# A change to a kernel

A Trainium2 kernel in Tile for eight cores. Each change is traced through the code before it is run; then its result is given, and at the end why.

## The reference

~~~python
import numpy as np
import jax
import jax.numpy as jnp
def _softmax(x, axis=-1):
    return jax.nn.softmax(x, axis=axis)
def _gelu(x):
    return jax.nn.gelu(x, approximate=True)
def _silu(x):
    return jax.nn.silu(x)
def _sigmoid(x):
    return jax.nn.sigmoid(x)
def _layernorm(x, axis=-1, eps=1e-05):
    m = jnp.mean(x, axis=axis, keepdims=True)
    v = jnp.var(x, axis=axis, keepdims=True)
    return (x - m) / jnp.sqrt(v + eps)
def _scatter_add(tgt, idx, src, axis=0):
    return tgt.at[idx].add(src)
def _segment_sum(src, seg, n):
    return jax.ops.segment_sum(src, seg, n)
kernel_name = 'mk_seq_preln_d1_jaxref_r8_322291'
def setup_float32(seed: int=0):
    np.random.seed(seed)
    _w = jnp.asarray
    def _L0_attn_setup():
        import jax, jax.numpy as jnp
        import numpy as np
        D_MODEL = 128
        NUM_HEADS = 16
        D_K = D_MODEL // NUM_HEADS
        MAX_LEN = 128
        BATCH = 8
        SEQ = 128
        key = jax.random.key(0)
        ks = jax.random.split(key, 12)
        s = 0.02
        inp = {'x': jax.random.normal(ks[0], (BATCH, SEQ, D_MODEL), dtype=jnp.float32), 'Wq': jax.random.normal(ks[1], (D_MODEL, D_MODEL), dtype=jnp.float32) * s, 'bq': jnp.zeros((D_MODEL,), dtype=jnp.float32), 'Wk': jax.random.normal(ks[2], (D_MODEL, D_MODEL), dtype=jnp.float32) * s, 'bk': jnp.zeros((D_MODEL,), dtype=jnp.float32), 'Wv': jax.random.normal(ks[3], (D_MODEL, D_MODEL), dtype=jnp.float32) * s, 'bv': jnp.zeros((D_MODEL,), dtype=jnp.float32), 'Wo': jax.random.normal(ks[4], (D_MODEL, D_MODEL), dtype=jnp.float32) * s, 'bo': jnp.zeros((D_MODEL,), dtype=jnp.float32), 'relative_k': jax.random.normal(ks[5], (2 * MAX_LEN - 1, D_K), dtype=jnp.float32), 'relative_v': jax.random.normal(ks[6], (2 * MAX_LEN - 1, D_K), dtype=jnp.float32)}
        return inp
    _L0_attn_in = _L0_attn_setup()
    def _L0_ffn_setup():
        import jax, jax.numpy as jnp
        import numpy as np
        TOP_K = 2
        def gelu(x):
            return jax.nn.gelu(x, approximate=False)
        key = jax.random.key(0)
        ks = jax.random.split(key, 6)
        B, L, D, H, E, S = (4, 256, 128, 256, 8, 2)
        sd = 0.02
        return {'x': jax.random.normal(ks[0], (B, L, D), dtype=jnp.float32), 'router_w': jax.random.normal(ks[1], (D, E), dtype=jnp.float32) * sd, 'router_b': jnp.zeros((E,), dtype=jnp.float32), 'w1': jax.random.normal(ks[2], (E, D, H), dtype=jnp.float32) * sd, 'b1': jnp.zeros((E, H), dtype=jnp.float32), 'w2': jax.random.normal(ks[3], (E, H, D), dtype=jnp.float32) * sd, 'b2': jnp.zeros((E, D), dtype=jnp.float32), 'sw1': jax.random.normal(ks[4], (S, D, H), dtype=jnp.float32) * sd, 'sb1': jnp.zeros((S, H), dtype=jnp.float32), 'sw2': jax.random.normal(ks[5], (S, H, D), dtype=jnp.float32) * sd, 'sb2': jnp.zeros((S, D), dtype=jnp.float32)}
    _L0_ffn_in = _L0_ffn_setup()
    _d = {'L0_attn_x': _L0_attn_in['x'], 'L0_attn_Wq': _L0_attn_in['Wq'], 'L0_attn_bq': _L0_attn_in['bq'], 'L0_attn_Wk': _L0_attn_in['Wk'], 'L0_attn_bk': _L0_attn_in['bk'], 'L0_attn_Wv': _L0_attn_in['Wv'], 'L0_attn_bv': _L0_attn_in['bv'], 'L0_attn_Wo': _L0_attn_in['Wo'], 'L0_attn_bo': _L0_attn_in['bo'], 'L0_attn_relative_k': _L0_attn_in['relative_k'], 'L0_attn_relative_v': _L0_attn_in['relative_v'], 'L0_ffn_router_w': _L0_ffn_in['router_w'], 'L0_ffn_router_b': _L0_ffn_in['router_b'], 'L0_ffn_w1': _L0_ffn_in['w1'], 'L0_ffn_b1': _L0_ffn_in['b1'], 'L0_ffn_w2': _L0_ffn_in['w2'], 'L0_ffn_b2': _L0_ffn_in['b2'], 'L0_ffn_sw1': _L0_ffn_in['sw1'], 'L0_ffn_sb1': _L0_ffn_in['sb1'], 'L0_ffn_sw2': _L0_ffn_in['sw2'], 'L0_ffn_sb2': _L0_ffn_in['sb2']}
    _x0 = _d['L0_attn_x']
    _d['L0_attn_x'] = jax.random.normal(jax.random.fold_in(jax.random.key(0), 1), (16, 512, 128), dtype=_x0.dtype)
    del _x0
    return _d
def reference_float32(L0_attn_x, L0_attn_Wq, L0_attn_bq, L0_attn_Wk, L0_attn_bk, L0_attn_Wv, L0_attn_bv, L0_attn_Wo, L0_attn_bo, L0_attn_relative_k, L0_attn_relative_v, L0_ffn_router_w, L0_ffn_router_b, L0_ffn_w1, L0_ffn_b1, L0_ffn_w2, L0_ffn_b2, L0_ffn_sw1, L0_ffn_sb1, L0_ffn_sw2, L0_ffn_sb2):
    def _L0_attn_ref(x, Wq, bq, Wk, bk, Wv, bv, Wo, bo, relative_k, relative_v):
        import jax, jax.numpy as jnp
        import numpy as np
        D_MODEL = 128
        NUM_HEADS = 16
        D_K = D_MODEL // NUM_HEADS
        MAX_LEN = 128
        BATCH = 8
        SEQ = 128
        B, L, D = x.shape
        H, dk = (NUM_HEADS, D_K)
        Q = (x @ Wq.T + bq).reshape(B, L, H, dk).transpose(0, 2, 1, 3)
        K = (x @ Wk.T + bk).reshape(B, L, H, dk).transpose(0, 2, 1, 3)
        V = (x @ Wv.T + bv).reshape(B, L, H, dk).transpose(0, 2, 1, 3)
        rel_pos = jnp.arange(L)[None, :] - jnp.arange(L)[:, None] + (MAX_LEN - 1)
        rel_k = relative_k[rel_pos]
        rel_v = relative_v[rel_pos]
        scale = 1.0 / np.sqrt(dk).astype(np.float32)
        scores = jnp.einsum('bhld,bhrd->bhlr', Q, K) * scale
        scores = scores + jnp.einsum('bhld,lrd->bhlr', Q, rel_k)
        attn = jax.nn.softmax(scores, axis=-1)
        out = jnp.einsum('bhlr,bhrd->bhld', attn, V)
        out = out + jnp.einsum('bhlr,lrd->bhld', attn, rel_v)
        out = out.transpose(0, 2, 1, 3).reshape(B, L, D)
        return out @ Wo.T + bo
    def _L0_ffn_ref(x, router_w, router_b, w1, b1, w2, b2, sw1, sb1, sw2, sb2):
        import jax, jax.numpy as jnp
        import numpy as np
        TOP_K = 2
        def gelu(x):
            return jax.nn.gelu(x, approximate=False)
        B, L, D = x.shape
        E = router_b.shape[0]
        S = sw1.shape[0]
        xf = x.reshape(-1, D)
        sh = gelu(jnp.einsum('nd,sdh->snh', xf, sw1) + sb1[:, None, :])
        shared_out = (jnp.einsum('snh,shd->nd', sh, sw2) + sb2.sum(0)) / S
        gates = xf @ router_w + router_b
        topv, topi = jax.lax.top_k(gates, TOP_K)
        probs = jax.nn.softmax(topv, axis=-1)
        comb = jnp.einsum('nke,nk->ne', jax.nn.one_hot(topi, E, dtype=xf.dtype), probs)
        h = gelu(jnp.einsum('nd,edh->enh', xf, w1) + b1[:, None, :])
        y = jnp.einsum('enh,ehd->end', h, w2) + b2[:, None, :]
        moe_out = jnp.einsum('ne,end->nd', comb, y)
        return (shared_out + moe_out).reshape(B, L, D)
    x = L0_attn_x
    x = x + _L0_attn_ref(_layernorm(x, axis=-1), L0_attn_Wq, L0_attn_bq, L0_attn_Wk, L0_attn_bk, L0_attn_Wv, L0_attn_bv, L0_attn_Wo, L0_attn_bo, L0_attn_relative_k, L0_attn_relative_v)
    x = x + _L0_ffn_ref(_layernorm(x, axis=-1), L0_ffn_router_w, L0_ffn_router_b, L0_ffn_w1, L0_ffn_b1, L0_ffn_w2, L0_ffn_b2, L0_ffn_sw1, L0_ffn_sb1, L0_ffn_sw2, L0_ffn_sb2)
    return x
_drawn_inputs = setup_float32
def setup_float32(seed=0):
    import zlib
    import numpy as np
    out = dict(_drawn_inputs(seed))
    spreads = {'L0_attn_bq': (0.0, 0.703),
     'L0_attn_bk': (0.0, 0.8),
     'L0_attn_bv': (0.0, 0.358),
     'L0_attn_bo': (0.0, 0.1),
     'L0_ffn_router_b': (0.0, 0.1),
     'L0_ffn_b1': (0.0, 0.688),
     'L0_ffn_b2': (0.0, 0.1),
     'L0_ffn_sb1': (0.0, 0.689),
     'L0_ffn_sb2': (0.0, 0.1)}
    factors = {'L0_attn_Wk': 8.0, 'L0_attn_Wv': 8.0}
    for name, (base, spread) in spreads.items():
        noise = np.random.default_rng([zlib.crc32(name.encode()), seed]).standard_normal(out[name].shape)
        drawn = base * np.exp(spread * noise) if base else spread * noise
        out[name] = jnp.asarray(drawn.astype(out[name].dtype))
    for name, factor in factors.items():
        out[name] = (out[name] * factor).astype(out[name].dtype)
    return out
def setup_inputs():
    return {k: jnp.asarray(v).astype(jnp.bfloat16) for k, v in setup_float32(0).items()}
def reference(**inputs):
    out = reference_float32(**{k: v.astype(jnp.float32) for k, v in inputs.items()})
    return jax.tree.map(lambda v: v.astype(jnp.bfloat16), out)
~~~

## The kernel

This version passes the check below.

~~~python
import math
import concourse.bass as bass
from concourse import mybir
from concourse.masks import make_identity
BF = mybir.dt.bfloat16
F32 = mybir.dt.float32
ACT = mybir.ActivationFunctionType
ALU = mybir.AluOpType
AX = mybir.AxisListType
ENG = mybir.EngineType
OFF = 505
UW = 1024
KW = 890
SCALE = 1.0 / math.sqrt(8.0)
def input_shard_spec():
    return {"L0_attn_x": ("core_a", None, None)}
def lstat(li):
    return 8 * (li // 2) + li % 2
def kernel(tc, ins, outs):
    nc = tc.nc
    PE, DVE, SC, PL, SP = nc.tensor, nc.vector, nc.scalar, nc.gpsimd, nc.sync
    out = outs[0]
    x = ins["L0_attn_x"]
    pid = nc.partition_id()
    q = pid % 4
    from contextlib import ExitStack
    es = ExitStack()
    with es:
        cst = es.enter_context(tc.sbuf_pool(name="cst", bufs=1))
        dram = es.enter_context(tc.tile_pool(name="dram", bufs=1, space=bass.MemoryType.DRAM))
        apool = es.enter_context(tc.sbuf_pool(name="apool", bufs=8))
        fes = ExitStack()
        fr = fes.enter_context(tc.sbuf_pool(name="fr", bufs=1))
        def mm(o, l, r, start, stop=True):
            return PE.matmul(o, l, r, start=start, stop=stop, skip_group_check=True)
        rk, rv = ins["L0_attn_relative_k"], ins["L0_attn_relative_v"]
        xt = fr.tile([128, 4, 8, 128], BF, name="xt")
        xv = x.rearrange("b (c p) d -> c p b d", p=128)
        wnat = fr.tile([128, 4, 128], BF, name="wnat")
        brow = cst.tile([2, 128], BF, name="brow")
        rkn = fr.tile([128, 2, 8], BF, name="rkn")
        def row(n):
            return ins[n].rearrange("(o d) -> o d", o=1)
        for hf in range(2):
            SP.dma_start(out=xt[:, 0, 4 * hf:4 * hf + 4], in_=xv[0, :, 4 * hf:4 * hf + 4])
        SC.dma_start(out=rkn[:, 0, :], in_=rk[0:128, :])
        SC.dma_start(out=rkn[0:127, 1, :], in_=rk[128:255, :])
        SC.dma_start(out=wnat[:, 2, :], in_=ins["L0_attn_Wv"][:, :])
        SP.dma_start(out=wnat[:, 0, :], in_=ins["L0_attn_Wk"][:, :])
        SP.dma_start(out=wnat[:, 1, :], in_=ins["L0_attn_Wq"][:, :])
        SP.dma_start(out=brow[0:1, :], in_=row("L0_attn_bq"))
        SP.dma_start(out=brow[1:2, :], in_=row("L0_attn_bv"))
        for c in range(1, 4):
            SP.dma_start(out=xt[:, c], in_=xv[c])
        SP.dma_start(out=wnat[:, 3, :], in_=ins["L0_attn_Wo"][:, :])
        QL = cst.tile([128, 3, 8, 8, 8, 4], BF, name="QL")
        ones = cst.tile([128, 8], BF, name="ones")
        DVE.memset(ones[:], 1.0)
        warm = cst.tile([128, 8], F32, name="warm")
        SC.activation(warm[:], ones[:], ACT.Exp)
        neghalf = cst.tile([128, 8], F32, name="neghalf")
        DVE.memset(neghalf[:], -0.5)
        euler = cst.tile([128, 8], F32, name="euler")
        DVE.memset(euler[:], math.e)
        ident = cst.tile([128, 128], BF, name="ident")
        make_identity(nc, ident[:])
        for c in range(3):
            DVE.memset(QL[:, c].rearrange("p l k b i -> p (l k b i)"), 0.0)
        wbase = 6 - 2 * q
        early = cst.tile([128, 4], BF, name="early")
        ql0 = QL[:, 0].rearrange("p l k b i -> p (l k b i)")
        DVE.tensor_copy(early[:, 0:1], ql0[:, bass.ds(wbase, 1)])
        DVE.tensor_copy(early[:, 1:2], ql0[:, bass.ds(q, 1)])
        extv = dram.tile([1024, 9], BF, name="extv")
        PL.dma_start(out=extv[0:129, 0:8], in_=rv[0:1, :].broadcast_to([129, 8]))
        PL.dma_start(out=extv[129:384, 0:8], in_=rv[:, :])
        PL.dma_start(out=extv[384:639, 0:8], in_=rv[:, :])
        PL.dma_start(out=extv[639:1024, 0:8], in_=rv[254:255, :].broadcast_to([385, 8]))
        PL.dma_start(out=extv[:, 8:9].rearrange("(p s) o -> p s o", p=128), in_=ones[:].unsqueeze(2))
        wbase = 6 - 2 * q
        maskh = cst.tile([128, 8], F32, name="maskh")
        DVE.tensor_reduce(maskh[:], ident[:].rearrange("p (f k d) -> p k f d", f=2, k=8), AX.XY, ALU.add)
        maskg = cst.tile([128, 4], F32, name="maskg")
        DVE.tensor_reduce(maskg[:], ident[:].rearrange("p (j g d) -> p g j d", j=4, g=4), AX.XY, ALU.add)
        selb = cst.tile([128, 8, 128], BF, name="selb")
        def build_selb():
            idv = ident[:].rearrange("p (f b k) -> p b f k", f=2, b=8)
            for b in range(8):
                PL.tensor_copy(selb[:, b, :].rearrange("p (m d) -> p m d", d=8).rearrange("p (f k) d -> p f k d", f=2),
                               idv[:, b].unsqueeze(3).broadcast_to([128, 2, 8, 8]))
        psS = es.enter_context(tc.psum_pool(name="psS", bufs=3))
        psA = es.enter_context(tc.psum_pool(name="psA", bufs=1))
        def ps2(dt=F32, n=1024):
            return psS.tile([128, n], dt, name="S")
        flip = [0]
        def ps1(dt=F32):
            flip[0] ^= 1
            return psA.tile([128, 512 if dt is F32 else 1024], dt, name="av" if flip[0] else "ar")
        wT = cst.tile([128, 4, 128], BF, name="wT")
        wc = fr.tile([128, 3, 128], BF, name="wc")
        wnm = fr.tile([128, 3], F32, name="wnm")
        wj = fr.tile([128, 128], BF, name="wj")
        bcol = cst.tile([128, 2], F32, name="bcol")
        bvt = cst.tile([128, 128], BF, name="bvt")
        bob2 = cst.tile([128, 128], F32, name="bob2")
        xn = fr.tile([128, 4, 8, 128], BF, name="xn")
        xnT = fr.tile([128, 4, 1024], BF, name="xnT")
        KT = cst.tile([128, 4, 8, 128], BF, name="KT")
        KT2 = cst.tile([128, 2, 8, 128], BF, name="KT2")
        V = cst.tile([128, 4, 8, 128], BF, name="V")
        xnTo = fr.tile([128, 4, 8, 16, 2], BF, name="xnTo")
        Qall = fr.tile([128, 4, 8, 32], BF, name="Qall")
        Qli = fr.tile([128, 3, 8, 8, 4], BF, name="Qli")
        Qd = dram.tile([3, 128, 256], BF, name="Qd")
        Qx = cst.tile([128, 8, 8, 128], BF, name="Qx")
        stt = fr.tile([128, 4, 8, 6], F32, name="stt")
        rstd1 = fr.tile([128, 4, 8], F32, name="rstd1")
        var1 = fr.tile([128, 4, 8], F32, name="var1")
        def center(i):
            SC.activation(wj[:], wnat[:, i, :], ACT.Copy, scale=-1.0 / 128, accum_out=wnm[:, i:i + 1])
            SC.activation(wc[:, i, :], wnat[:, i, :], ACT.Identity, bias=wnm[:, i:i + 1])
        def bn(c, lo, hi):
            for i in range(lo, hi):
                DVE.bn_stats(stt[:, c, i, :], xt[:, c, i, :])
        def variance(pool, st, v, n, shape):
            d = pool.tile([128, *shape], F32, name=n + "d")
            sv = pool.tile([128, *shape], F32, name=n + "s")
            at = [slice(None)] * (1 + len(shape))
            DVE.tensor_tensor(d[:], st[(*at, 1)], st[(*at, 4)], ALU.subtract)
            DVE.scalar_tensor_tensor(sv[:], st[(*at, 2)], 128e-5, st[(*at, 5)], ALU.add, ALU.add)
            DVE.scalar_tensor_tensor(d[:], d[:], 0.25, d[:], ALU.mult, ALU.mult)
            DVE.scalar_tensor_tensor(v, sv[:], 1.0 / 128, d[:], ALU.mult, ALU.add)
        def chunk_var(c, lo=0, hi=8):
            variance(fr, stt[:, c, lo:hi], var1[:, c, lo:hi], f"a{c}{lo}", [hi - lo])
            PL.tensor_tensor(rstd1[:, c, lo:hi], var1[:, c, lo:hi], neghalf[:, lo:hi], ALU.pow)
        def scale_x(eng, c, lo, hi):
            if eng is SC:
                for i in range(lo, hi):
                    SC.activation(xn[:, c, i, :], xt[:, c, i, :], ACT.Copy, scale=rstd1[:, c, i:i + 1])
            else:
                eng.tensor_tensor(xn[:, c, lo:hi, :], xt[:, c, lo:hi, :], rstd1[:, c, lo:hi].unsqueeze(2).broadcast_to([128, hi - lo, 128]), ALU.mult)
        def trans(c, hf, ev):
            p = ps1(BF)
            for i in range(4):
                PE.transpose(p[:, 128 * i:128 * i + 128], xn[:, c, 4 * hf + i, :], ident[:])
            ev(xnT[:, c, 512 * hf:512 * hf + 512], p[:, 0:512])
        def own(c):
            DVE.tensor_copy(xnTo[:, c].unsqueeze(3), xnT[:, c].rearrange("p (b i q e) -> p b i q e", b=8, i=16, q=4)[:, :, :, bass.ds(q, 1), :])
        def qproj(c):
            p = ps1()
            mm(p[:, 0:256], wT[:, 1, :], xnTo[:, c].rearrange("p b i e -> p (b i e)"), True)
            DVE.tensor_scalar(Qall[:, c].rearrange("p b l -> p (b l)"), p[:, 0:256], bcol[:, 0:1], None, ALU.add)
        def kproj(c, hf, ev):
            p = ps1()
            mm(p[:, 0:512], wT[:, 0, :], xnT[:, c, 512 * hf:512 * hf + 512], True)
            ev(KT[:, c, 4 * hf:4 * hf + 4, :].rearrange("p b r -> p (b r)"), p[:, 0:512])
        def kt2(c):
            DVE.tensor_scalar(KT2[:, c - 2].rearrange("p b r -> p (b r)"), KT[:, c].rearrange("p b r -> p (b r)"), bcol[:, 1:2], None, ALU.add)
        def qx(eng, c, lo, hi):
            for k in range(lo, hi):
                if eng is SC:
                    SC.activation(Qx[:, k, :, 32 * c:32 * c + 32], Qall[:, c], ACT.Copy, scale=maskh[:, k:k + 1])
                else:
                    eng.tensor_scalar(Qx[:, k, :, 32 * c:32 * c + 32], Qall[:, c], maskh[:, k:k + 1], None, ALU.mult)
        def rowpos(l):
            return 16 * (l // 2) + 8 * (1 - l % 2)
        def ql(c):
            PL.tensor_copy(Qli[:, c - 1], Qall[:, c].rearrange("p b (i l) -> p l b i", l=8))
            SP.dma_start(out=Qd[c - 1], in_=Qli[:, c - 1].rearrange("p l b i -> p (l b i)"))
            qv = Qd[c - 1].rearrange("(f k d) (l m) -> f l d k m", f=2, k=8, l=8)
            for l in range(8):
                for f in range(2):
                    SP.dma_start(out=QL[64 * f + rowpos(l):64 * f + rowpos(l) + 8, c - 1, l].rearrange("p k b i -> p k (b i)"), in_=qv[f, l])
        def chunk_v(c, hf):
            p = ps1()
            for i in range(4):
                mm(p[:, 128 * i:128 * i + 128], xnT[:, c, 512 * hf + 128 * i:512 * hf + 128 * i + 128], wT[:, 2, :], i == 0)
            DVE.tensor_copy(V[:, c, 4 * hf:4 * hf + 4, :].rearrange("p t d -> p (t d)"), p[:, 0:512])
        RkW = fr.tile([128, 1024], BF, name="RkW")
        RkT = cst.tile([128, 1024], BF, name="RkT")
        RkS = cst.tile([128, 1024], BF, name="RkS")
        extkr = fr.tile([128, 2, 16, 8], BF, name="extkr")
        kd = dram.tile([8, 1024], BF, name="kd")
        DVE.tensor_copy(extkr[:, 0], rkn[:, 0, :].unsqueeze(1).broadcast_to([128, 16, 8]))
        DVE.tensor_copy(extkr[0:127, 1], rkn[0:127, 1, :].unsqueeze(1).broadcast_to([127, 16, 8]))
        cp = DVE.tensor_copy
        prk = ps1(BF)
        PE.transpose(prk[:, 0:128], extkr[:, 0].rearrange("p h d -> p (h d)"), ident[:])
        PE.transpose(prk[:, 128:255], extkr[0:127, 1].rearrange("p h d -> p (h d)"), ident[0:127, 0:127])
        center(0)
        center(1)
        center(2)
        bn(0, 0, 4)
        chunk_var(0, 0, 4)
        bn(0, 4, 8)
        chunk_var(0, 4, 8)
        DVE.tensor_copy(RkW[:, 384:639], prk[:, 0:255])
        PL.tensor_copy(RkW[:, 129:384], RkW[:, 384:639])
        PL.tensor_copy(RkW[:, 0:129], RkW[:, 384:385].broadcast_to([128, 129]))
        PL.tensor_copy(RkW[:, 639:1024], RkW[:, 638:639].broadcast_to([128, 385]))
        PL.tensor_copy(RkT[:, 0:1018], RkW[:, bass.ds(wbase, 1018)])
        pw = ps1(BF)
        for i in range(2):
            PE.transpose(pw[:, 128 * i:128 * i + 128], wc[:, i, :], ident[:])
        PE.transpose(pw[:, 256:258], brow[:], ident[0:2, 0:2])
        scale_x(DVE, 0, 0, 4)
        DVE.tensor_scalar(wT[:, 0, :], pw[:, 0:128], SCALE, None, ALU.mult)
        DVE.tensor_copy(wT[:, 1, :], pw[:, 128:256])
        DVE.tensor_copy(bcol[:, 0:1], pw[:, 256:257])
        DVE.tensor_copy(bvt[:], pw[:, 257:258].broadcast_to([128, 128]))
        scale_x(DVE, 0, 4, 6)
        scale_x(SC, 0, 6, 8)
        trans(0, 0, cp)
        trans(0, 1, SC.copy)
        bn(1, 0, 3)
        DVE.tensor_copy(bcol[:, 1:2], RkW[:, 638:639])
        own(0)
        kproj(0, 0, SC.copy)
        qproj(0)
        qx(DVE, 0, 0, 5)
        qx(SC, 0, 5, 8)
        kproj(0, 1, SC.copy)
        bn(1, 3, 8)
        chunk_var(1)
        SP.dma_start(out=kd[:, :], in_=RkW[0:8, :])
        for lh in range(4):
            ksrc = kd[:, bass.ds(wbase + (24 - 8 * lh), 993)]
            for f in range(2):
                SP.dma_start(out=RkS[64 * f + 16 * lh:64 * f + 16 * lh + 16, 25:1017],
                             in_=bass.AP(ksrc.tensor, ksrc.offset, [[1, 2], [1024, 8], [1, 992]]))
        RV = cst.tile([128, KW, 9], BF, name="RV")
        bob = cst.tile([128, 128], BF, name="bob")
        SP.dma_start(out=bob[:], in_=row("L0_attn_bo").broadcast_to([128, 128]))
        vsrc = extv[bass.ds(wbase, KW + 127), :]
        SP.dma_start(out=RV[:].rearrange("p k d -> p (k d)"), in_=bass.AP(vsrc.tensor, vsrc.offset, [[9, 128], [1, KW * 9]]))
        def late_loads():
            xo = fr.tile([128, 4, 256], BF, name="xo")
            xov = x.rearrange("b (lb i q e) d -> lb b i q (e d)", lb=4, q=4, e=2)
            for lb in range(4):
                SP.dma_start(out=xo[:, lb, :].rearrange("p (o f) -> p o f", o=1), in_=xov[lb][:, :, bass.ds(q, 1), :])
            return xo
        w1 = cst.tile([128, 10, 256], BF, name="w1")
        w2 = cst.tile([128, 10, 2, 128], BF, name="w2")
        rw = cst.tile([128, 8], BF, name="rw")
        rbb = cst.tile([128, 8], BF, name="rbb")
        b1n = cst.tile([20, 128], BF, name="b1n")
        b2n = cst.tile([10, 128], BF, name="b2n")
        SP.dma_start(out=b1n[0:4, :], in_=ins["L0_ffn_sb1"].rearrange("e (c h) -> (e c) h", c=2))
        SP.dma_start(out=b1n[4:20, :], in_=ins["L0_ffn_b1"].rearrange("e (c h) -> (e c) h", c=2))
        SP.dma_start(out=b2n[0:8, :], in_=ins["L0_ffn_b2"][:, :])
        SP.dma_start(out=b2n[8:10, :], in_=ins["L0_ffn_sb2"][:, :])
        def ffn_loads():
            SP.dma_start(out=w1[:, 0:2, :], in_=ins["L0_ffn_sw1"].rearrange("e d h -> d e h"))
            SP.dma_start(out=w2[:, 0:2], in_=ins["L0_ffn_sw2"].rearrange("e (c h) d -> h e c d", c=2))
            SP.dma_start(out=w1[:, 2:10, :], in_=ins["L0_ffn_w1"].rearrange("e d h -> d e h"))
            SP.dma_start(out=w2[:, 2:10], in_=ins["L0_ffn_w2"].rearrange("e (c h) d -> h e c d", c=2))
            SP.dma_start(out=rw[:], in_=ins["L0_ffn_router_w"][:, :])
            SP.dma_start(out=rbb[:], in_=row("L0_ffn_router_b").broadcast_to([128, 8]))
        xres = cst.tile([128, 4, 2, 128], F32, name="xres")
        ocs = [cst.tile([128, 8, 32], F32, name=f"oc{i}") for i in range(2)]
        ocn = cst.tile([128, 4, 2, 8, 16], BF, name="ocn")
        R = cst.tile([128, 128], F32, name="R")
        Rb = cst.tile([128, 128], BF, name="Rb")
        orel = cst.tile([128, 8, 32], BF, name="orel")
        OT = cst.tile([32, 8, 2, 8, 8], BF, name="OT")
        Ats = {}
        AVt = {}
        def pair(lb, c, s):
            if (lb, c) not in Ats:
                At = apool.tile([128, 32, 128], BF, name="At")
                Ats[(lb, c)] = At
            A = Ats[(lb, c)]
            lh, bq = s // 2, s % 2
            skip = 128 * c - (128 * lb + 64 * lh + 63) >= 127
            li0 = 32 * lb + 16 * lh
            S = psS.tile([128, 2, 512], F32, name="S")
            Sv = S[:].rearrange("p f (l b k) -> p f b l k", l=16, b=4)
            for b4 in range(4):
                b = 4 * bq + b4
                for f in range(2):
                    lo = 64 * f
                    kk = (KT2[lo:lo + 64, c - 2, b, :] if skip else KT[lo:lo + 64, c, b, :])
                    mm(Sv[:, f, b4], kk, Qx[lo:lo + 64, :, b, li0:li0 + 16].rearrange("p k l -> p l k"), b4 == 0)
            if not skip and lb == 0:
                for l in range(16):
                    u0 = 128 * c - lstat(li0 + l) + OFF
                    for f in range(2):
                        lo = 64 * f
                        mm(S[:, f, 32 * l:32 * l + 32], RkT[lo:lo + 64, u0:u0 + 128],
                           Qx[lo:lo + 64, :, 4 * bq:4 * bq + 4, li0 + l].rearrange("p k b -> p b k"), False)
            elif not skip:
                for g in range(2):
                    I = li0 // 8 + g
                    u0 = 128 * c - 32 * I + OFF
                    for f in range(2):
                        lo = 64 * f
                        mm(S[:, f, 256 * g:256 * g + 256], RkS[lo:lo + 64, u0:u0 + 128],
                           QL[lo:lo + 64, I // 4 - 1, :, :, 4 * bq:4 * bq + 4, I % 4].rearrange("p l k b -> p l b k"), False)
            SC.activation(A[:, 16 * lh:16 * lh + 16, :].rearrange("p l (f b m) -> p f l b m", f=2, b=2)[:, :, :, bq, :],
                          S[:].rearrange("p f (l m) -> p f l m", l=16), ACT.Exp)
        def av_part(lb, bq, c, alt=False):
            if c == 0:
                AVt[bq] = psS.tile([128, 4, 32, 4], F32, name="S") if alt else psA.tile([128, 4, 32, 4], F32, name="av")
            av = AVt[bq]
            A = Ats[(lb, c)][:].rearrange("p l (f b k) -> p f b l k", f=2, b=8)
            for b4 in range(4):
                b = 4 * bq + b4
                for j in range(4):
                    mm(av[32 * j:32 * j + 32, b4], V[:, c, b, 32 * j:32 * j + 32],
                       A[:, j // 2, b, :, 4 * (j % 2):4 * (j % 2) + 4], b4 == 0 and c == 0)
            if c == 3:
                o = ocs[lb % 2][:, 4 * bq:4 * bq + 4, :]
                DVE.tensor_scalar(o, av[:, :, :, 0], maskg[:, 0:1], None, ALU.mult)
                for g in range(1, 4):
                    DVE.scalar_tensor_tensor(o, av[:, :, :, g], maskg[:, g:g + 1], o, ALU.mult, ALU.add)
        def ar_part(lb, c, h):
            if c == 0 and h == 0:
                AVt["ar"] = psA.tile([128, 32, 9], F32, name="ar")
            ar = AVt["ar"]
            for l in range(16 * h, 16 * h + 16):
                kk = 128 * c - lstat(32 * lb + l) + OFF
                mm(ar[:, l, :], Ats[(lb, c)][:, l, :], RV[:, kk, :], l == 0 and c == 0)
            if c == 3 and h == 1:
                sl = slice(32 * lb, 32 * lb + 32)
                DVE.reciprocal(R[:, sl], ar[:, :, 8])
                DVE.tensor_tensor(orel[:].rearrange("p d l -> p l d"), ar[:, :, 0:8],
                                  R[:, sl].unsqueeze(2).broadcast_to([128, 32, 8]), ALU.mult)
                DVE.tensor_copy(Rb[:, sl], R[:, sl])
        chain = {"n": 0}
        def cps(dt):
            if "S" not in chain:
                return psS.tile([128, 1024 if dt is F32 else 2048], dt, name="S")
            chain["n"] ^= 1
            p = chain["S"][:, chain["n"]]
            return p if dt is F32 else p.bitcast(BF)
        def t1_part(lb, alt=False):
            t1 = (cps(BF)[0:32, 0:1024].rearrange("p (d f b k) -> p d f b k", d=8, f=2, b=8) if alt
                  else psA.tile([32, 8, 2, 8, 8], BF, name="ar"))
            for d in range(8):
                PE.transpose(t1[:, d].rearrange("p f b k -> p (f b k)"), orel[:, d, :], ident[:])
            for f in range(2):
                DVE.tensor_copy(OT[:, :, f].rearrange("p b k d -> p d b k"), t1[:, :, f])
        def t2_part(lb, alt=False):
            sl = slice(32 * lb, 32 * lb + 32)
            oc = ocs[lb % 2]
            t2 = cps(F32) if alt else psA.tile([128, 512], F32, name="ar")
            rel = t2[:, 256:384].bitcast(BF)
            for b in range(8):
                mm(t2[:, 32 * b:32 * b + 32], selb[:, b, :], Rb[:, sl], b == 0)
            for b in range(8):
                PE.transpose(rel[:, 32 * b:32 * b + 32], OT[:, b].rearrange("p f k d -> p (f k d)"), ident[0:32, 0:32])
            DVE.tensor_tensor(oc[:], oc[:], t2[:, 0:256].rearrange("p (b l) -> p b l", b=8), ALU.mult)
            DVE.tensor_tensor(ocn[:, lb].rearrange("p e b i -> p b i e"), oc[:].rearrange("p b (i e) -> p b i e", e=2),
                              rel.rearrange("p (b i e) -> p b i e", b=8, e=2), ALU.add)
        def wv2():
            p = ps1(BF)
            PE.transpose(p[:, 0:128], wc[:, 2, :], ident[:])
            PE.transpose(p[:, 128:256], wnat[:, 3, :], ident[:])
            DVE.tensor_copy(wT[:, 2:4, :].rearrange("p a b -> p (a b)"), p[:, 0:256])
        def out_bias():
            p = ps1()
            mm(p[:, 0:128], bvt[:], wT[:, 3, :], True)
            DVE.tensor_tensor(bob2[:], p[:, 0:128], bob[:], ALU.add)
        hold = {}
        def xo_load():
            hold["xo"] = late_loads()
        def residual():
            PL.tensor_tensor(xres[:], hold["xo"][:].rearrange("p b (e d) -> p b e d", e=2),
                             bob2[:].unsqueeze(1).unsqueeze(1).broadcast_to([128, 4, 2, 128]), ALU.add)
            PL.tensor_scalar(w2[:, 0:2], w2[:, 0:2], 0.5, None, ALU.mult)
        def norm_x(c):
            scale_x(DVE, c, 0, 4)
            scale_x(DVE, c, 4, 8)
        b1T = cst.tile([128, 20], F32, name="b1T")
        def bias1():
            p = ps1(BF)
            PE.transpose(p[:, 0:20], b1n[:], ident[0:20, 0:20])
            DVE.tensor_copy(b1T[:], p[:, 0:20])
        L = {}
        def open_late():
            fes.close()
            lt = es.enter_context(tc.sbuf_pool(name="lt", bufs=1, reuse_waits="tile"))
            L["tpool"] = es.enter_context(tc.sbuf_pool(name="tpool", bufs=3, reuse_waits="tile"))
            L["hpool"] = es.enter_context(tc.sbuf_pool(name="hpool", bufs=7, reuse_waits="tile"))
            for n, sh, dt in (("x1", [4, 2, 128], F32), ("xn2", [8, 128], BF), ("xn2T", [8, 128], BF), ("comb", [8, 8], F32), ("combb", [8, 8], BF),
                              ("st2", [8, 6], F32), ("v2", [8], F32), ("m2", [8], F32), ("g", [8, 8], F32), ("m8", [8, 8], F32), ("sel", [8, 8], F32),
                              ("pr", [2, 8], F32), ("dif", [8], F32), ("vd", [8], F32), ("vs", [8], F32)):
                L[n] = lt.tile([128, *sh], dt, name=n)
            L["cT"] = lt.tile([10, 1024], BF, name="cT")
            PL.memset(L["cT"][:], 0.5)
            L["osb"] = [lt.tile([128, 2, 2, 128], BF, name=f"osb{i}") for i in range(2)]
            L["every"] = [lt.tile([128, 8, 512], BF, name=f"every{i}") for i in range(2)]
        def post1(lb):
            x1, st2, v2, m2, d, sv = L["x1"], L["st2"], L["v2"], L["m2"], L["vd"], L["vs"]
            p = cps(F32)
            for e in range(2):
                mm(p[:, 128 * e:128 * e + 128], ocn[:, lb, e].rearrange("p b i -> p (b i)"), wT[:, 3, :], e == 0)
            DVE.tensor_tensor(x1[:, lb], p[:, 0:256].rearrange("p (e d) -> p e d", e=2), xres[:, lb], ALU.add)
            t = slice(2 * lb, 2 * lb + 2)
            for e in range(2):
                DVE.bn_stats(st2[:, 2 * lb + e, :], x1[:, lb, e, :])
            DVE.tensor_tensor(d[:, t], st2[:, t, 1], st2[:, t, 4], ALU.subtract)
            DVE.scalar_tensor_tensor(sv[:, t], st2[:, t, 2], 128e-5, st2[:, t, 5], ALU.add, ALU.add)
            DVE.scalar_tensor_tensor(d[:, t], d[:, t], 0.25, d[:, t], ALU.mult, ALU.mult)
            DVE.scalar_tensor_tensor(v2[:, t], sv[:, t], 1.0 / 128, d[:, t], ALU.mult, ALU.add)
            PL.tensor_tensor(v2[:, t], v2[:, t], neghalf[:, 0:2], ALU.pow)
            DVE.tensor_tensor(m2[:, t], st2[:, t, 1], st2[:, t, 4], ALU.add)
            DVE.tensor_scalar_mul(m2[:, t], m2[:, t], 0.5)
        def post2d(lb):
            x1, xn2, v2, m2 = L["x1"], L["xn2"], L["v2"], L["m2"]
            for e in range(2):
                i = 2 * lb + e
                DVE.tensor_scalar(xn2[:, i, :], x1[:, lb, e, :], m2[:, i:i + 1], v2[:, i:i + 1], ALU.subtract, ALU.mult)
        def post2t(lb):
            p = cps(BF)
            for e in range(2):
                PE.transpose(p[:, 128 * e:128 * e + 128], L["xn2"][:, 2 * lb + e, :], ident[:])
            DVE.tensor_copy(L["xn2T"][:, 2 * lb:2 * lb + 2, :].rearrange("p t d -> p (t d)"), p[:, 0:256])
        def post3(lb):
            g, m8, dif = L["g"], L["m8"], L["dif"]
            t = slice(2 * lb, 2 * lb + 2)
            p = cps(F32)
            for e in range(2):
                mm(p[:, 8 * e:8 * e + 8], L["xn2T"][:, 2 * lb + e, :], rw[:], e == 0)
            DVE.tensor_tensor(g[:, t], p[:, 0:16].rearrange("p (t e) -> p t e", t=2), rbb[:].unsqueeze(1).broadcast_to([128, 2, 8]), ALU.add)
            for e in range(2):
                DVE.max(m8[:, 2 * lb + e, :], g[:, 2 * lb + e, :])
            DVE.tensor_tensor(dif[:, t], m8[:, t, 1], m8[:, t, 0], ALU.subtract)
            PL.tensor_tensor(dif[:, t], euler[:, 0:2], dif[:, t], ALU.pow)
        def post4d(lb):
            g, m8, dif, pr, sel, comb, combb = L["g"], L["m8"], L["dif"], L["pr"], L["sel"], L["comb"], L["combb"]
            t = slice(2 * lb, 2 * lb + 2)
            bc = [128, 2, 8]
            DVE.tensor_scalar(pr[:, 0, t], dif[:, t], 1.0, None, ALU.add)
            DVE.tensor_tensor(sel[:, t], g[:, t], m8[:, t, 0:1].broadcast_to(bc), ALU.is_ge)
            DVE.reciprocal(pr[:, 0, t], pr[:, 0, t])
            DVE.tensor_tensor(comb[:, t], g[:, t], m8[:, t, 1:2].broadcast_to(bc), ALU.is_ge)
            DVE.tensor_tensor(pr[:, 1, t], pr[:, 0, t], dif[:, t], ALU.mult)
            DVE.tensor_tensor(pr[:, 0, t], pr[:, 0, t], pr[:, 1, t], ALU.subtract)
            DVE.tensor_tensor(comb[:, t], comb[:, t], pr[:, 1, t].unsqueeze(2).broadcast_to(bc), ALU.mult)
            DVE.tensor_tensor(sel[:, t], sel[:, t], pr[:, 0, t].unsqueeze(2).broadcast_to(bc), ALU.mult)
            DVE.tensor_tensor(comb[:, t], comb[:, t], sel[:, t], ALU.add)
            DVE.tensor_copy(combb[:, t], comb[:, t])
        def post4t(lb):
            p = cps(BF)
            for e in range(2):
                PE.transpose(p[0:8, 128 * e:128 * e + 128], L["combb"][:, 2 * lb + e, :], ident[:])
            DVE.tensor_copy(L["cT"][0:8, 256 * lb:256 * lb + 256], p[0:8, 0:256])
        hs = {}
        def ffn_h(hf, e):
            p = psS.tile([128, 2, 512], F32, name="S")
            h = L["hpool"].tile([128, 2, 512], BF, name="h")
            for c in range(2):
                mm(p[:, c, :], w1[:, e, 128 * c:128 * c + 128], L["xn2T"][:, 4 * hf:4 * hf + 4, :].rearrange("p t d -> p (t d)"), True)
            for c in range(2):
                SC.activation(h[:, c, :], p[:, c, :], ACT.Gelu, bias=b1T[:, 2 * e + c:2 * e + c + 1])
            hs[(hf, e)] = h
        ys = {}
        def ffn_y(hf, e):
            h = hs.pop((hf, e))
            x1, comb = L["x1"], L["comb"]
            if e != 1:
                ys[0] = psA.tile([128, 512], F32, name="av" if e % 2 == 0 else "ar")
            y = ys[0]
            for t in range(4):
                for c in range(2):
                    mm(y[:, 128 * t:128 * t + 128], h[:, c, 128 * t:128 * t + 128], w2[:, e, c, :], t == 0 and c == 0 and e != 1)
                if e == 1:
                    tt = 4 * hf + t
                    mm(y[:, 128 * t:128 * t + 128], L["cT"][:, 128 * tt:128 * tt + 128], b2n[:], False)
            a = x1[:, 2 * hf:2 * hf + 2]
            if e == 1:
                DVE.tensor_tensor(a, a, y[:].rearrange("p (b e d) -> p b e d", b=2, e=2), ALU.add)
            elif e in (2, 4, 6):
                tmp = L["tpool"].tile([128, 2, 2, 128], F32, name="tmp")
                DVE.tensor_tensor(tmp[:].rearrange("p b e d -> p (b e) d"), y[:].rearrange("p (t d) -> p t d", t=4),
                                  comb[:, 4 * hf:4 * hf + 4, e - 2:e - 1].broadcast_to([128, 4, 128]), ALU.mult)
                PL.tensor_tensor(a, a, tmp[:], ALU.add)
            elif e > 2:
                for t in range(4):
                    ai = x1[:, 2 * hf + t // 2, t % 2, :]
                    o = ai if e < 9 else L["osb"][hf][:, t // 2, t % 2, :]
                    DVE.scalar_tensor_tensor(o, y[:, 128 * t:128 * t + 128], comb[:, 4 * hf + t, e - 2:e - 1], ai, ALU.mult, ALU.add)
        ov = out.rearrange("(h b) (hf lb i q e) d -> hf h lb b i q (e d)", h=2, hf=2, lb=2, q=4, e=2)
        def gather(hf):
            every, osb = L["every"][hf], L["osb"][hf]
            with tc.collective(replica_groups=[list(range(8))], shared_outs=[every[:]], sems=1) as cc:
                (recv,) = cc.sems
                cc.remote_dma_broadcast_einops(every[:], osb[:].rearrange("p b e d -> p (b e d)"), remote_sem=recv, repeat="R p f -> S p R f")
                cc.wait_inc(recv, 16, acquire=[every[:]])
            for h in range(2):
                for lb in range(2):
                    SP.dma_start(out=ov[hf, h, lb], in_=every[:, 4 * h:4 * h + 4, 256 * lb:256 * lb + 256])
        def av(lb, bq, *cs):
            for c in cs:
                av_part(lb, bq, c)
        def ar(lb, *us):
            for u in us:
                ar_part(lb, u // 2, u % 2)
        def P0(*ns):
            for n in ns:
                pair(0, n // 4, n % 4)
        P0(0)
        norm_x(1)
        trans(1, 0, cp)
        trans(1, 1, cp)
        bn(2, 0, 4)
        P0(1)
        kproj(1, 0, cp)
        kproj(1, 1, cp)
        bn(2, 4, 8)
        chunk_var(2)
        P0(2, 3)
        own(1)
        qproj(1)
        ql(1)
        norm_x(2)
        trans(2, 0, cp)
        trans(2, 1, cp)
        bn(3, 0, 8)
        chunk_var(3)
        P0(4)
        kproj(2, 0, cp)
        kproj(2, 1, cp)
        kt2(2)
        P0(5, 6, 7)
        norm_x(3)
        trans(3, 0, cp)
        trans(3, 1, cp)
        P0(8)
        kproj(3, 0, cp)
        kproj(3, 1, cp)
        kt2(3)
        P0(9, 10)
        own(2)
        qproj(2)
        ql(2)
        own(3)
        P0(11)
        qproj(3)
        ql(3)
        qx(DVE, 1, 0, 8)
        wv2()
        P0(12)
        chunk_v(0, 0)
        P0(13)
        chunk_v(1, 0)
        P0(14, 15)
        build_selb()
        xo_load()
        ffn_loads()
        chunk_v(2, 0)
        chunk_v(3, 0)
        out_bias()
        for c in (2, 3):
            qx(PL, c, 0, 8)
        residual()
        def P(lb, j):
            for n in (2 * j, 2 * j + 1):
                if lb < 3:
                    pair(lb, n // 4, n % 4)
                else:
                    pair(lb, (n % 8) // 2, 2 * (n % 2) + n // 8)
        P(1, 0)
        chunk_v(0, 1)
        chunk_v(1, 1)
        av(0, 0, 0, 1)
        P(1, 1)
        av(0, 0, 2, 3)
        P(1, 2)
        chunk_v(2, 1)
        chunk_v(3, 1)
        bias1()
        ar(0, 0, 1)
        P(1, 3)
        av(0, 1, 0, 1)
        P(1, 4)
        av(0, 1, 2, 3)
        P(1, 5)
        ar(0, 2, 3)
        P(1, 6)
        ar(0, 4, 5)
        P(1, 7)
        ar(0, 6, 7)
        open_late()
        P(2, 0)
        av(1, 0, 0, 1)
        t1_part(0)
        P(2, 1)
        t2_part(0)
        av(1, 0, 2, 3)
        P(2, 2)
        ar(1, 0, 1)
        P(2, 3)
        post1(0)
        av(1, 1, 0, 1)
        post2d(0)
        P(2, 4)
        post2t(0)
        av(1, 1, 2, 3)
        P(2, 5)
        post3(0)
        ar(1, 2, 3)
        P(2, 6)
        post4d(0)
        ar(1, 4, 5)
        P(2, 7)
        post4t(0)
        ar(1, 6, 7)
        P(3, 0)
        av(2, 0, 0, 1)
        t1_part(1)
        P(3, 1)
        t2_part(1)
        av(2, 0, 2, 3)
        P(3, 2)
        ar(2, 0, 1)
        P(3, 3)
        post1(1)
        av(2, 1, 0, 1, 2, 3)
        post2d(1)
        P(3, 4)
        post2t(1)
        ar(2, 2, 3, 4)
        P(3, 5)
        post3(1)
        ar(2, 5, 6, 7)
        av(3, 0, 0, 1)
        P(3, 6)
        post4d(1)
        av(3, 0, 2, 3)
        t1_part(2, alt=True)
        ar(3, 0, 1)
        P(3, 7)
        post4t(1)
        ar(3, 2, 3, 4)
        av(3, 1, 0, 1, 2)
        SC.activation(warm[:], ones[:], ACT.Gelu)
        chain["S"] = psS.tile([128, 2, 512], F32, name="S")
        ffn_h(0, 0)
        ffn_h(0, 1)
        ar(3, 5, 6, 7)
        av(3, 1, 3)
        t2_part(2, alt=True)
        ffn_h(0, 2)
        t1_part(3, alt=True)
        post1(2)
        ffn_h(0, 3)
        ffn_y(0, 0)
        ffn_y(0, 1)
        t2_part(3, alt=True)
        post2d(2)
        ffn_h(0, 4)
        ffn_y(0, 2)
        post1(3)
        ffn_h(0, 5)
        post2t(2)
        ffn_y(0, 3)
        post2d(3)
        ffn_h(0, 6)
        post3(2)
        ffn_y(0, 4)
        ffn_h(0, 7)
        post2t(3)
        ffn_y(0, 5)
        post4d(2)
        ffn_h(0, 8)
        post3(3)
        ffn_y(0, 6)
        ffn_h(0, 9)
        post4t(2)
        ffn_y(0, 7)
        post4d(3)
        ffn_h(1, 0)
        ffn_y(0, 8)
        ffn_h(1, 1)
        post4t(3)
        ffn_y(0, 9)
        gather(0)
        ffn_h(1, 2)
        for e in range(10):
            if e + 3 < 10:
                ffn_h(1, e + 3)
            ffn_y(1, e)
        gather(1)
~~~

## The check

Each version is built for the chip and then run in the instruction-level simulator with its race detector on. The run must end, and the outputs must be finite and agree with the reference within bounds. A version can fail by a data race, a semaphore race, a deadlock, NaN or inf, wrong values, a read of memory that it has not written, or a refusal by the build. The simulator fills memory that was never written with NaN and refuses most reads of bytes that still belong to an earlier tile. Tile gives a tile its slot at its first write; tiles of one tag take their slots in the order in which the code first writes them, while other ready work may be reordered; a deadlock over slots is found when the kernel is built.

## Change 1, to the kernel above

~~~diff
--- before.py
+++ after.py
@@ -471,7 +471,7 @@
             a = x1[:, 2 * hf:2 * hf + 2]
             if e == 1:
                 DVE.tensor_tensor(a, a, y[:].rearrange("p (b e d) -> p b e d", b=2, e=2), ALU.add)
-            elif e in (2, 4, 6):
+            elif e in ():
                 tmp = L["tpool"].tile([128, 2, 2, 128], F32, name="tmp")
                 DVE.tensor_tensor(tmp[:].rearrange("p b e d -> p (b e) d"), y[:].rearrange("p (t d) -> p t d", t=4),
                                   comb[:, 4 * hf:4 * hf + 4, e - 2:e - 1].broadcast_to([128, 4, 128]), ALU.mult)
@@ -587,52 +587,53 @@
         av(1, 0, 0, 1)
         t1_part(0)
         P(2, 1)
-        t2_part(0)
         av(1, 0, 2, 3)
         P(2, 2)
+        t2_part(0)
+        av(1, 1, 0, 1)
+        P(2, 3)
+        av(1, 1, 2, 3)
+        P(2, 4)
         ar(1, 0, 1)
-        P(2, 3)
         post1(0)
-        av(1, 1, 0, 1)
+        P(2, 5)
+        ar(1, 2, 3)
         post2d(0)
-        P(2, 4)
+        P(2, 6)
         post2t(0)
-        av(1, 1, 2, 3)
-        P(2, 5)
-        post3(0)
-        ar(1, 2, 3)
-        P(2, 6)
-        post4d(0)
         ar(1, 4, 5)
         P(2, 7)
-        post4t(0)
+        post3(0)
         ar(1, 6, 7)
         P(3, 0)
         av(2, 0, 0, 1)
         t1_part(1)
+        post4d(0)
         P(3, 1)
         t2_part(1)
         av(2, 0, 2, 3)
         P(3, 2)
-        ar(2, 0, 1)
+        post4t(0)
+        av(2, 1, 0, 1)
+        ar(2, 0)
         P(3, 3)
         post1(1)
-        av(2, 1, 0, 1, 2, 3)
+        av(2, 1, 2, 3)
+        ar(2, 1, 2)
+        P(3, 4)
+        ar(2, 3, 4, 5)
         post2d(1)
-        P(3, 4)
+        P(3, 5)
         post2t(1)
-        ar(2, 2, 3, 4)
-        P(3, 5)
+        av(3, 0, 0, 1)
+        ar(2, 6, 7)
+        P(3, 6)
         post3(1)
-        ar(2, 5, 6, 7)
-        av(3, 0, 0, 1)
-        P(3, 6)
-        post4d(1)
         av(3, 0, 2, 3)
-        t1_part(2, alt=True)
         ar(3, 0, 1)
         P(3, 7)
-        post4t(1)
+        t1_part(2, alt=True)
+        post4d(1)
         ar(3, 2, 3, 4)
         av(3, 1, 0, 1, 2)
         SC.activation(warm[:], ones[:], ACT.Gelu)
@@ -644,6 +645,7 @@
         t2_part(2, alt=True)
         ffn_h(0, 2)
         t1_part(3, alt=True)
+        post4t(1)
         post1(2)
         ffn_h(0, 3)
         ffn_y(0, 0)
~~~

### Trace

1. Hunks in order.
   - `ffn_y`: the test `e in (2, 4, 6)` becomes `e in ()`. It touches `tpool` tag `tmp`, PSUM `y`, `x1` and `comb`.
   - Blocks lb=2 and lb=3: `t2_part`, `av`, `ar`, `post1`, `post2d`, `post2t`, `post3`, `post4d`, `post4t` and `t1_part(2, alt=True)` are reordered. They touch tags `av` and `ar` (one slot each), `S` (three slots), `orel`, `OT`, `ocs`, `Rb`, `ocn` and `Ats`.
   - Tail: `post4t(1)` moves after `t1_part(3, alt=True)`, so it takes a half of `chain["S"]`.

2. Do the `ffn_y` branches still cover every e? They now read `if e == 1`, `elif e in ()`, `elif e > 2`.
   - e=0 takes none, as intended: its sum stays in `y`, because e=1 allocates no new tile and opens with start false.
   - e=1 adds `y` to `x1`.
   - e=2: `2 in ()` is false and `2 > 2` is false, so no branch runs.
   - e=3 to 9 take the last branch, with `comb[..., e - 2:e - 1]`, so 4 and 6 are still added.

3. What happens to y at e=2? `if e != 1` gives a fresh `av` tile, and eight matmuls fill it with h times `w2[:, 2, c, :]`. Index 2 is routed expert 0, since `w1[:, 2:10]` and `w2[:, 2:10]` hold the routed weights. At e=3 `ys[0]` becomes the `ar` tile, and at e=4 the `av` slot is rewritten. Nothing reads the e=2 tile, for hf=0 or hf=1. Its gate `comb[..., 0:1]` is used by no other e. The product comb·y for expert 0 is therefore lost; only its b2 enters, through `cT` and `b2n` at e=1.

4. Is the loss large enough to show? LN rows have unit variance and w1 is 0.02·N, so the pre-activation spread is about 0.02·√128 = 0.23, with bias 0.688 on top. h is then near 0.45 rms, and y is near 0.45·√256·0.02 ≈ 0.14. Gates are near 0.5 for two of eight experts, so about a quarter of the rows lose roughly 0.07 rms per element, with peaks of a few tenths. A bf16 rounding of an output near 1 is about 0.004. The exact bound is not printed, but the error is far above rounding.

5. Does the unread tile or unused `tpool` stop the build? A PSUM tile written and never read leaves only write-after-write on one engine. The Trainium skill's PSUM page says matmuls start and complete in program order, so PSUM writes land in issue order. Whether an empty pool is refused is not shown; no printed line makes it so.

6. `av` tag order: (1,0), (1,1), (2,0), (2,1), (3,0), (3,1). Each reaches c=3 before the next opens at c=0: `av(2, 1, 2, 3)` follows P(3,3) and `av(3, 0, 0, 1)` follows P(3,5). No lifetime is split across another.

7. `ar` tag order: t1(0), t2(0), ar(1) units 0–7, t1(1), t2(1), ar(2) as 0 / 1,2 / 3,4,5 / 6,7, then ar(3,0). All eight units of lb=2 are present and finish before lb=3 opens. The `post` calls use `S`, so no cycle arises here.

8. Shared SBUF.
   - `orel`: `t1_part(0)` reads before ar(1,7) writes; `t1_part(1)` before ar(2,7); `t1_part(2)` before ar(3,7).
   - `OT`: `t2_part(0)` precedes `t1_part(1)`; `t2_part(1)` precedes `t1_part(2)`.
   - `ocs[0]`: t2(0) reads before av(2,0) reaches c=3. `ocs[1]`: t2(1) reads before av(3,0) reaches c=3.

9. `At` slots, eight of them: (3,c) takes over from (1,c), whose last reader `ar(1, 6, 7)` precedes P(3,0). lb=3 pairs n=0..7 cover bq=0 for all c by P(3,3), so `av(3, 0, 0, 1)` reads written bytes; bq=1 for c=0 to 2 is done by P(3,6), and for c=3 by P(3,7).

10. Does `post4t(1)` still precede its reader? It comes before `ffn_y(0, 1)`, which reads `cT[:, 0:512]`. `post4d(1)` fills `combb` earlier. In the chain the halves now go t2(2)=1, t1(3)=0, post4t(1)=1, post1(2)=0. Each is consumed before its half returns, and Tile orders accesses to one tile.

11. Forecast: the reordering holds up, but the first hunk drops routed expert 0 on every schedule. The run should end with finite outputs that miss that term, so wrong values are expected. The remaining doubt is whether the unseen bound tolerates a relative error of about 3 percent.

Verdict before the run: it gives wrong values (chance of passing: 8 in 100).

### Result

The version gave wrong values.

~~~text
AssertionError: relative error 3.671390e-02 > 2e-2
assert 0.03671390418618049 < 0.02
~~~

## Trying a fix

Steps 2 and 3 found this fault. The reported relative error, 3.671390e-02 against the bound 2e-2, fits their lost expert 0 term. The test `elif e > 2:` must admit e = 2, which keeps the empty Pool branch and the new order that the change wanted.

~~~diff
--- before.py
+++ after.py
@@ -477,5 +477,5 @@
                                   comb[:, 4 * hf:4 * hf + 4, e - 2:e - 1].broadcast_to([128, 4, 128]), ALU.mult)
                 PL.tensor_tensor(a, a, tmp[:], ALU.add)
-            elif e > 2:
+            elif e > 1:
                 for t in range(4):
                     ai = x1[:, 2 * hf + t // 2, t % 2, :]
~~~

With `elif e > 1:` each e from 2 to 9 adds its gated product once, and e = 2 uses `comb` column 0. `post4d` fills the gates of both halves before `ffn_y` reads them. No tile or slot is added; eight more DVE instructions read the `av` tile over the two halves. The remaining risk is a second numerical slip in the reordered blocks hidden under the first, and the trace of their tags and buffers makes that unlikely. Chance of passing: 95 in 100.

The patched version passed the check.

The patched version passed, so the missing `e = 2` term was the fault and no second numerical error stood above the bound; it was not run on a chip. The patch cures the fault and gives up no part of the change: `elif e in ():` and the new order stay. The reordered blocks passed as a whole, and no run tested a hunk alone.

## Why change 1 failed

The deciding rule comes from the code: each routed e must reach exactly one branch that adds `y` to `x1` or `osb`. Before the change, `elif e in (2, 4, 6):` caught e=2, so the boundary `elif e > 2:` did no harm. A chip would give wrong values as well, because the instruction that adds the term is never emitted.

The trace in hindsight. The forecast was right, and for the real cause. Steps 2 and 3 decided it; step 4 gave the size.

The recount agrees: 0.45·16·0.02 = 0.144, and the chain halves run 1, 0, 1, 0 in step 10. Step 11's "about 3 percent" was stated without its arithmetic, yet 0.07·√0.25 = 0.035 supports it if the output is near unit rms.

The result settles the doubt over the unprinted bound. It also settles step 5: the run reached the comparison, so neither the unread tile nor the unused `tpool` stopped the build. The patched version keeps `e in ()` and the reordering, and it passed, so the order traced in steps 6 to 10 also holds in the simulator. The trace named no second fault, and none showed.

To carry over. When a change empties one arm of an if/elif chain that dispatches loop indices, run every index through the remaining tests and confirm that each tile produced is still consumed; here the boundary `e > 2` left out e=2.
